# A change to a kernel

A Trainium2 kernel in Tile. Each change is traced through the code before it is run; then its result is given, and at the end why.

## The inputs

The reference program's inputs, by name, type and shape:

~~~text
L0_attn_hidden_states: float32 [8, 256, 256]
L0_attn_Wq: float32 [256, 256]
L0_attn_Wk: float32 [64, 256]
L0_attn_Wv: float32 [64, 256]
L0_attn_Wo: float32 [256, 256]
L0_ffn_gate_w: float32 [16, 256]
L0_ffn_expert_bias: float32 [16]
L0_ffn_w1: float32 [16, 256, 176]
L0_ffn_w2: float32 [16, 176, 256]
L0_ffn_w3: float32 [16, 256, 176]
L0_ffn_sw1: float32 [256, 352]
L0_ffn_sw2: float32 [352, 256]
L0_ffn_sw3: float32 [256, 352]
L0_c: float32 [8, 256]
L0_wmod: float32 [256, 1536]
~~~

## The kernel

This version passes the check below.

~~~python
import math
from contextlib import ExitStack
import concourse.bass as bass
import concourse.tile as tile
from concourse import mybir
from concourse.masks import make_identity
from concourse._compat import with_exitstack
F32 = mybir.dt.float32
AF = mybir.ActivationFunctionType
ALU = mybir.AluOpType
AX = mybir.AxisListType
PSUM = bass.MemoryType.PSUM
P = 128
B, S, HID = 8, 256, 256
NT = S // P
NK = HID // P
H, KV, D = 8, 2, 32
REP = H // KV
NH = H + 2 * KV
SW = 64
SCALAR = 256.0
QK_EPS = 1e-6
LN_EPS = 1e-5
SOFTCAP = 30.0
E, INTER, NSH = 16, 176, 2
TOPK, G, TOPK_G = 4, 4, 2
EG = E // G
NE = E + NSH
FF = NE * INTER
NFC = (FF + P - 1) // P
GRP = 4
NGRP = (NFC + GRP - 1) // GRP
@with_exitstack
def kernel_body(
    ctx: ExitStack,
    tc: tile.TileContext,
    x_in: bass.AP,
    wqkvT: bass.AP,
    woT: bass.AP,
    gate_wT: bass.AP,
    expert_bias: bass.AP,
    w1: bass.AP,
    w2: bass.AP,
    w3: bass.AP,
    sw1: bass.AP,
    sw2: bass.AP,
    sw3: bass.AP,
    c_in: bass.AP,
    wmod: bass.AP,
    rope: bass.AP,
    out: bass.AP,
):
    nc = tc.nc
    const = ctx.enter_context(tc.tile_pool(name="const", bufs=1))
    keep = ctx.enter_context(tc.tile_pool(name="keep", bufs=B))
    c_sb = const.tile([B, HID], F32)
    nc.sync.dma_start(out=c_sb, in_=c_in)
    xs = []
    for b in range(B):
        xs.append(keep.tile([P, NT, HID], F32, tag="x", name=f"x_{b}"))
    def load_x(b):
        nc.sync.dma_start(out=xs[b], in_=x_in[b].rearrange("(t p) d -> p t d", p=P))
    load_x(0)
    mctx = ctx.enter_context(ExitStack())
    mp = mctx.enter_context(tc.tile_pool(name="modw", bufs=1))
    mps = mctx.enter_context(tc.tile_pool(name="modps", bufs=2, space=PSUM))
    wmod_sb = mp.tile([P, NK, 6 * HID], F32)
    nc.sync.dma_start(out=wmod_sb, in_=wmod.rearrange("(k p) n -> p k n", p=P))
    wqkv_sb = const.tile([P, NK, NH * D], F32)
    nc.sync.dma_start(out=wqkv_sb, in_=wqkvT.rearrange("(k p) n -> p k n", p=P))
    rope_sb = const.tile([P, NT, 2, D], F32)
    nc.sync.dma_start(out=rope_sb, in_=rope.rearrange("(t p) a d -> p t a d", p=P))
    load_x(1)
    wo_sb = const.tile([P, NK, HID], F32)
    nc.sync.dma_start(out=wo_sb, in_=woT.rearrange("(k p) n -> p k n", p=P))
    gw_sb = const.tile([P, NK, E], F32)
    nc.sync.dma_start(out=gw_sb, in_=gate_wT.rearrange("(k p) n -> p k n", p=P))
    bias_sb = const.tile([P, E], F32)
    nc.sync.dma_start(
        out=bias_sb,
        in_=expert_bias.rearrange("(o e) -> o e", o=1).to_broadcast([P, E]),
    )
    for b in range(2, B):
        load_x(b)
    w13_sb = const.tile([P, NK, NE, 2 * INTER], F32)
    w2_sb = const.tile([P, NFC, HID], F32)
    for e0 in range(0, E, EG):
        for half, w in enumerate((w1, w3)):
            for k in range(NK):
                nc.sync.dma_start(
                    out=w13_sb[:, k, e0 : e0 + EG, half * INTER : (half + 1) * INTER],
                    in_=w[e0 : e0 + EG, k * P : (k + 1) * P, :].rearrange("e p h -> p e h"),
                )
    for half, w in enumerate((sw1, sw3)):
        for k in range(NK):
            nc.sync.dma_start(
                out=w13_sb[:, k, E:NE, half * INTER : (half + 1) * INTER],
                in_=w[k * P : (k + 1) * P, :].rearrange("p (s h) -> p s h", s=NSH),
            )
    n_routed = E * INTER // P
    n_shared = NSH * INTER // P
    tail = NSH * INTER - n_shared * P
    w2_rows = w2.rearrange("e h d -> (e h) d")
    for c0 in range(0, n_routed, n_routed // 2):
        c1 = c0 + n_routed // 2
        nc.sync.dma_start(
            out=w2_sb[:, c0:c1, :],
            in_=w2_rows[c0 * P : c1 * P, :].rearrange("(c p) d -> p c d", p=P),
        )
    nc.sync.dma_start(
        out=w2_sb[:, n_routed : n_routed + n_shared, :],
        in_=sw2[0 : n_shared * P, :].rearrange("(c p) d -> p c d", p=P),
    )
    nc.sync.dma_start(out=w2_sb[:tail, NFC - 1, :], in_=sw2[n_shared * P :, :])
    ident = const.tile([P, P], F32)
    make_identity(nc, ident)
    nhalf = const.tile([P, NT * NH], F32)
    nc.gpsimd.memset(nhalf, -0.5)
    cap = const.tile([P, S + P], F32)
    nc.gpsimd.memset(cap, 1.0)
    nc.gpsimd.affine_select(
        out=cap[:, 0:S], in_=cap[:, 0:S], compare_op=ALU.is_ge, fill=-1.0,
        base=0, pattern=[[1, S]], channel_multiplier=-1,
    )
    nc.gpsimd.affine_select(
        out=cap[:, 0:S], in_=cap[:, 0:S], compare_op=ALU.is_ge, fill=-1.0,
        base=SW - 1, pattern=[[-1, S]], channel_multiplier=1,
    )
    nc.gpsimd.tensor_copy(cap[:, S : S + P], cap[:, 0:P])
    pmask = const.tile([P, P], F32)
    nc.gpsimd.memset(pmask, -1.0)
    nc.scalar.activation(pmask, pmask, AF.Exp, scale=SOFTCAP)
    lowG = const.tile([P, G, G], F32)
    lowE = const.tile([P, E, E], F32)
    for low, n in ((lowG, G), (lowE, E)):
        nc.gpsimd.memset(low, 1.0)
        nc.gpsimd.affine_select(
            out=low, in_=low, compare_op=ALU.is_gt, fill=0.0,
            base=0, pattern=[[1, n], [-1, n]], channel_multiplier=0,
        )
    pick = const.tile([B, B, P], F32)
    nc.vector.tensor_copy(pick, ident[0:B, 0:B].unsqueeze(2).to_broadcast([B, B, P]))
    gates = const.tile([B, 2, HID], F32)
    modT = const.tile([P, 4, NK, B], F32)
    mod_sb = mp.tile([B, 6, HID], F32)
    sig = mp.tile([B, HID], F32)
    nc.scalar.activation(sig, c_sb, AF.Exp, scale=-1.0)
    nc.vector.tensor_scalar(sig, sig, 1.0, None, ALU.add)
    nc.vector.reciprocal(sig, sig)
    sc = mp.tile([B, HID], F32)
    nc.vector.tensor_tensor(sc, c_sb, sig, ALU.mult)
    pt = mps.tile([P, NK, B], F32, tag="pt", name="scT_ps")
    for k in range(NK):
        nc.tensor.transpose(pt[:, k, :], sc[:, k * P : (k + 1) * P], ident[:B, :B])
    scT = mp.tile([P, NK, B], F32)
    nc.vector.tensor_copy(scT, pt)
    mod_flat = mod_sb.rearrange("p a d -> p (a d)")
    for n in range(3):
        pm = mps.tile([B, 512], F32, tag="pm", name=f"mod_ps_{n}")
        for k in range(NK):
            nc.tensor.matmul(
                out=pm,
                lhsT=scT[:, k, :],
                rhs=wmod_sb[:, k, n * 512 : (n + 1) * 512],
                start=(k == 0),
                stop=(k == NK - 1),
            )
        nc.vector.tensor_copy(mod_flat[:, n * 512 : (n + 1) * 512], pm)
    for a in (1, 4):
        nc.vector.tensor_scalar(mod_sb[:, a, :], mod_sb[:, a, :], 1.0, None, ALU.add)
    pt2 = mps.tile([P, 4, NK, B], F32, tag="pt", name="modT_ps")
    for i, a in enumerate((0, 1, 3, 4)):
        for k in range(NK):
            nc.tensor.transpose(
                pt2[:, i, k, :], mod_sb[:, a, k * P : (k + 1) * P], ident[:B, :B]
            )
    nc.vector.tensor_copy(modT, pt2)
    for i, a in enumerate((2, 5)):
        g = mod_sb[:, a, :]
        sgn = mp.tile([B, HID], F32, tag="sgn", name=f"sgn_{i}")
        nc.vector.tensor_scalar(sgn, g, 0.0, 2.0, ALU.is_ge, ALU.mult)
        mag = mp.tile([B, HID], F32, tag="mag", name=f"mag_{i}")
        nc.vector.scalar_tensor_tensor(mag, g, -1.0, g, ALU.mult, ALU.max)
        nc.vector.tensor_scalar(mag, mag, 0.25, None, ALU.max)
        nc.vector.scalar_tensor_tensor(gates[:, i, :], sgn, -1.0, mag, ALU.add, ALU.mult)
    mctx.close()
    gbs, h2Ts, cws = [], [], []
    with ExitStack() as actx:
        wk = actx.enter_context(tc.tile_pool(name="wk", bufs=2))
        prob = actx.enter_context(tc.tile_pool(name="prob", bufs=3))
        ps_m = actx.enter_context(tc.tile_pool(name="ps_m", bufs=3, space=PSUM))
        ps_s = actx.enter_context(tc.tile_pool(name="ps_s", bufs=2, space=PSUM))
        ps_o = actx.enter_context(tc.tile_pool(name="ps_o", bufs=1, space=PSUM))
        def misc(name):
            return ps_m.tile([P, 512], F32, tag="mm", name=name)
        def layernorm(src, name):
            st = wk.tile([P, NT, 6], F32, tag="ln_st", name=f"st_{name}")
            mv = wk.tile([P, NT, 2], F32, tag="ln_mv", name=f"mv_{name}")
            for t in range(NT):
                nc.vector.bn_stats(st[:, t, :], src[:, t, :])
                nc.vector.bn_aggr(mv[:, t, :], st[:, t, :])
            rs = wk.tile([P, NT, 1], F32, tag="ln_rs", name=f"rs_{name}")
            nc.vector.tensor_scalar(rs, mv[:, :, 1:2], LN_EPS, None, ALU.add)
            nc.gpsimd.tensor_tensor(rs[:, :, 0], rs[:, :, 0], nhalf[:, 0:NT], ALU.pow)
            xn = wk.tile([P, NT, HID], F32, tag="xn", name=f"xn_{name}")
            for t in range(NT):
                nc.vector.tensor_scalar(
                    xn[:, t, :], src[:, t, :], mv[:, t, 0:1], rs[:, t, :],
                    ALU.subtract, ALU.mult,
                )
            return xn
        def transposed(src, name):
            pt = misc(f"pt_{name}").rearrange("p (k s) -> p k s", k=NK)
            for k in range(NK):
                for t in range(NT):
                    nc.tensor.transpose(
                        pt[:, k, t * P : (t + 1) * P], src[:, t, k * P : (k + 1) * P], ident
                    )
            return pt
        def modulate(dst, pt, i, b):
            nc.vector.tensor_scalar(
                dst[:, 0, :], pt[:, 0, :], modT[:, i + 1, 0, b : b + 1],
                modT[:, i, 0, b : b + 1], ALU.mult, ALU.add,
            )
            nc.scalar.activation(
                dst[:, 1, :], pt[:, 1, :], AF.Identity,
                bias=modT[:, i, 1, b : b + 1], scale=modT[:, i + 1, 1, b : b + 1],
            )
        st1, st2, st3 = {}, {}, {}
        def qkv_stage(b):
            xn = layernorm(xs[b], f"a{b}")
            pt = transposed(xn, f"a{b}")
            hT = wk.tile([P, NK, S], F32, tag="hT", name=f"hT_{b}")
            modulate(hT, pt, 0, b)
            raw = wk.tile([P, NT, H + KV, D], F32, tag="raw", name=f"raw_{b}")
            r = wk.tile([P, NT, NH, D], F32, tag="r", name=f"r_{b}")
            for t in range(NT):
                pq = misc(f"pq_{b}_{t}")
                for k in range(NK):
                    nc.tensor.matmul(
                        out=pq[:, 0 : NH * D],
                        lhsT=hT[:, k, t * P : (t + 1) * P],
                        rhs=wqkv_sb[:, k, :],
                        start=(k == 0),
                        stop=(k == NK - 1),
                    )
                pqh = pq[:, 0 : NH * D].rearrange("p (h d) -> p h d", d=D)
                nc.scalar.copy(raw[:, t], pqh[:, 0 : H + KV, :])
                nc.scalar.copy(r[:, t, H + KV : NH, :], pqh[:, H + KV : NH, :])
            rot = wk.tile([P, NT, H + KV, D], F32, tag="scr", name=f"rot_{b}")
            hd = D // 2
            for t in range(NT):
                shape = [P, H + KV, D]
                nc.gpsimd.tensor_tensor(
                    r[:, t, 0 : H + KV, :], raw[:, t],
                    rope_sb[:, t, 0, :].unsqueeze(1).to_broadcast(shape), ALU.mult,
                )
            for lo, hi in ((0, hd), (hd, 0)):
                nc.vector.tensor_tensor(
                    rot[:, :, :, lo : lo + hd], raw[:, :, :, hi : hi + hd],
                    rope_sb[:, :, 1, lo : lo + hd].unsqueeze(2)
                    .to_broadcast([P, NT, H + KV, hd]),
                    ALU.mult,
                )
            nc.vector.tensor_tensor(
                r[:, :, 0 : H + KV, :], r[:, :, 0 : H + KV, :], rot, ALU.add
            )
            rf = r.rearrange("p t h d -> p (t h) d")
            n = NT * NH
            mean = wk.tile([P, n], F32, tag="mean", name=f"mean_{b}")
            nc.vector.tensor_reduce(mean, rf, AX.X, ALU.add)
            nc.vector.tensor_scalar(mean, mean, 1.0 / D, None, ALU.mult)
            nc.vector.tensor_tensor(
                rf, rf, mean.unsqueeze(2).to_broadcast([P, n, D]), ALU.subtract
            )
            sq = wk.tile([P, n, D], F32, tag="scr", name=f"sq_{b}")
            nc.scalar.activation(sq, rf, AF.Square)
            rstd = wk.tile([P, NT, NH], F32, tag="rstd", name=f"rstd_{b}")
            rstdf = rstd.rearrange("p t h -> p (t h)")
            nc.vector.tensor_reduce(rstdf, sq, AX.X, ALU.add)
            nc.vector.tensor_scalar(rstdf, rstdf, 1.0 / D, QK_EPS, ALU.mult, ALU.add)
            nc.gpsimd.tensor_tensor(rstdf, rstdf, nhalf, ALU.pow)
            qn = wk.tile([P, NT, H, D], F32, tag="qn", name=f"qn_{b}")
            nc.vector.tensor_tensor(
                qn, r[:, :, 0:H, :],
                rstd[:, :, 0:H].unsqueeze(3).to_broadcast([P, NT, H, D]), ALU.mult,
            )
            kn = wk.tile([P, NT, KV, REP, D], F32, tag="kn", name=f"kn_{b}")
            for t in range(NT):
                shape = [P, KV, REP, D]
                nc.gpsimd.tensor_tensor(
                    kn[:, t],
                    r[:, t, H : H + KV, :].unsqueeze(2).to_broadcast(shape),
                    rstd[:, t, H : H + KV].unsqueeze(2).unsqueeze(3).to_broadcast(shape),
                    ALU.mult,
                )
            va = wk.tile([P, NT, KV, D + 1], F32, tag="va", name=f"va_{b}", bufs=3)
            nc.gpsimd.memset(va[:, :, :, D : D + 1], 1.0)
            nc.vector.tensor_tensor(
                va[:, :, :, 0:D], r[:, :, H + KV : NH, :],
                rstd[:, :, H + KV : NH].unsqueeze(3).to_broadcast([P, NT, KV, D]), ALU.mult,
            )
            st1[b] = (qn, kn, va)
        def qk_transpose_stage(b):
            qn, kn, va = st1.pop(b)
            qT = wk.tile([P, NK, S], F32, tag="qT", name=f"qT_{b}")
            kT = wk.tile([P, KV, S], F32, tag="kT", name=f"kT_{b}")
            pt = transposed(qn.rearrange("p t h d -> p t (h d)"), f"q{b}")
            nc.scalar.copy(qT, pt)
            pt = transposed(kn.rearrange("p t g r d -> p t (g r d)"), f"k{b}")
            nc.vector.tensor_copy(kT, pt)
            st2[b] = (qT, kT, va)
        def attention_stage(b):
            qT, kT, va = st2.pop(b)
            at = wk.tile([P, NT, H, D], F32, tag="at", name=f"at_{b}")
            scale = SCALAR / math.sqrt(D) / SOFTCAP
            probs, outs = {}, {}
            def scores(pr):
                c = 2 * pr // REP
                ps = ps_s.tile([P, 2, 512], F32, tag="sc", name=f"sc_{b}_{pr}")
                for j in range(2):
                    r0 = ((2 * pr + j) % REP) * D
                    rows = slice(r0, r0 + D)
                    nc.tensor.matmul(
                        out=ps[:, j, 0:S], lhsT=kT[rows, c, 0:P], rhs=qT[rows, c, :],
                        start=True, stop=True,
                    )
                    nc.tensor.matmul(
                        out=ps[:, j, S : S + P], lhsT=kT[rows, c, P:S], rhs=qT[rows, c, P:S],
                        start=True, stop=True,
                    )
                th = prob.tile([P, 2, S + P], F32, tag="th", name=f"th_{b}_{pr}")
                nc.scalar.activation(th, ps[:, :, 0 : S + P], AF.Tanh, scale=scale)
                nc.vector.tensor_tensor(
                    th, th, cap.unsqueeze(1).to_broadcast([P, 2, S + P]), ALU.min
                )
                nc.scalar.activation(th, th, AF.Exp, scale=SOFTCAP)
                probs[pr] = th
            def values(pr):
                pe = probs.pop(pr)
                c = 2 * pr // REP
                if c not in outs:
                    outs[c] = ps_o.tile([P, NT, REP, 64], F32, tag="o", name=f"o_{b}_{c}")
                po = outs[c]
                for j in range(2):
                    i = (2 * pr + j) % REP
                    for t, blocks in enumerate(
                        (
                            (pe[:, j, 0:P], pmask),
                            (pe[:, j, P:S], pe[:, j, S : S + P]),
                        )
                    ):
                        for kb, lhsT in enumerate(blocks):
                            nc.tensor.matmul(
                                out=po[:, t, i, 0 : D + 1], lhsT=lhsT, rhs=va[:, kb, c, :],
                                start=(kb == 0), stop=(kb == NT - 1),
                            )
                if (2 * pr + 2) % REP == 0:
                    rec = wk.tile([P, NT, REP], F32, tag="rec", name=f"rec_{b}_{c}")
                    nc.vector.reciprocal(rec, po[:, :, :, D])
                    nc.vector.tensor_tensor(
                        at[:, :, c * REP : (c + 1) * REP, :], po[:, :, :, 0:D],
                        rec.unsqueeze(3).to_broadcast([P, NT, REP, D]), ALU.mult,
                    )
            npr = H // 2
            for pr in range(npr + 1):
                if pr < npr:
                    scores(pr)
                if pr >= 1:
                    values(pr - 1)
            st3[b] = at
        def project_stage(b):
            at = st3.pop(b)
            pg = misc(f"pg_{b}")
            nc.tensor.matmul(
                out=pg, lhsT=pick[:, b, :], rhs=gates.rearrange("p a d -> p (a d)"),
                start=True, stop=True,
            )
            ga = wk.tile([P, HID], F32, tag="ga", name=f"ga_{b}")
            gb = keep.tile([P, HID], F32, tag="gb", name=f"gb_{b}")
            nc.scalar.copy(ga, pg[:, 0:HID])
            nc.scalar.copy(gb, pg[:, HID : 2 * HID])
            pt = transposed(at.rearrange("p t h d -> p t (h d)"), f"o{b}")
            aT = wk.tile([P, NK, S], F32, tag="aT", name=f"aT_{b}")
            nc.scalar.copy(aT, pt)
            pw = misc(f"pw_{b}").rearrange("p (t d) -> p t d", t=NT)
            for t in range(NT):
                for k in range(NK):
                    nc.tensor.matmul(
                        out=pw[:, t, :], lhsT=aT[:, k, t * P : (t + 1) * P], rhs=wo_sb[:, k, :],
                        start=(k == 0), stop=(k == NK - 1),
                    )
            ao = wk.tile([P, NT, HID], F32, tag="ao", name=f"ao_{b}")
            nc.vector.tensor_tensor(
                ao, pw, ga.unsqueeze(1).to_broadcast([P, NT, HID]), ALU.mult
            )
            nc.gpsimd.tensor_tensor(xs[b], xs[b], ao, ALU.add)
            gbs.append(gb)
            st3[b] = layernorm(xs[b], f"f{b}")
        def route_stage(b):
            pt = transposed(st3.pop(b), f"f{b}")
            h2T = keep.tile([P, NK, S], F32, tag="h2T", name=f"h2T_{b}")
            modulate(h2T, pt, 2, b)
            h2Ts.append(h2T)
            pr = misc(f"pr_{b}")[:, 0 : NT * E].rearrange("p (t e) -> p t e", t=NT)
            for t in range(NT):
                for k in range(NK):
                    nc.tensor.matmul(
                        out=pr[:, t, :], lhsT=h2T[:, k, t * P : (t + 1) * P], rhs=gw_sb[:, k, :],
                        start=(k == 0), stop=(k == NK - 1),
                    )
            def small(shape, tag, bufs=2):
                return wk.tile(shape, F32, tag=tag, name=f"{tag}_{b}", bufs=bufs)
            sg = small([P, NT, E], "sg")
            nc.scalar.activation(sg, pr, AF.Exp, scale=-1.0)
            nc.vector.tensor_scalar(sg, sg, 1.0, None, ALU.add)
            nc.vector.reciprocal(sg, sg)
            sb = small([P, NT, E], "sb")
            nc.vector.tensor_tensor(
                sb, sg, bias_sb.unsqueeze(1).to_broadcast([P, NT, E]), ALU.add
            )
            gs = small([P, NT, G], "gs")
            nc.vector.tensor_reduce(
                gs, sb.rearrange("p t (g e) -> p t g e", g=G), AX.X, ALU.max
            )
            def beaten(v, n, low, tag):
                shape = [P, NT, n, n]
                mine = v.unsqueeze(3).to_broadcast(shape)
                other = v.unsqueeze(2).to_broadcast(shape)
                gt = small(shape, f"gt{tag}", 1)
                nc.vector.tensor_tensor(gt, other, mine, ALU.is_gt)
                eq = small(shape, f"eq{tag}", 1)
                nc.vector.tensor_tensor(eq, other, mine, ALU.is_equal)
                for t in range(NT):
                    nc.gpsimd.tensor_tensor(eq[:, t], eq[:, t], low, ALU.mult)
                nc.vector.tensor_tensor(gt, gt, eq, ALU.add)
                return gt
            gtg = beaten(gs, G, lowG, "g")
            rg = small([P, NT, G], "rg")
            nc.vector.tensor_reduce(rg, gtg, AX.X, ALU.add)
            gm = small([P, NT, G, EG], "gm")
            nc.vector.tensor_scalar(
                gm, rg.unsqueeze(3).to_broadcast([P, NT, G, EG]), float(TOPK_G), None, ALU.is_lt
            )
            gmf = gm.rearrange("p t g e -> p t (g e)")
            gte = beaten(sb, E, lowE, "e")
            nc.vector.tensor_tensor(
                gte, gte, gmf.unsqueeze(2).to_broadcast([P, NT, E, E]), ALU.mult
            )
            re = small([P, NT, E], "re")
            nc.vector.tensor_reduce(re, gte, AX.X, ALU.add)
            nc.vector.scalar_tensor_tensor(re, re, float(TOPK), gmf, ALU.is_lt, ALU.mult)
            nc.vector.tensor_tensor(re, re, sg, ALU.mult)
            ws = small([P, NT], "ws")
            nc.vector.tensor_reduce(ws, re, AX.X, ALU.add)
            nc.vector.reciprocal(ws, ws)
            cw = keep.tile([P, NT, NE], F32, tag="cw", name=f"cw_{b}")
            nc.gpsimd.memset(cw[:, :, E:NE], 1.0)
            nc.vector.tensor_tensor(
                cw[:, :, 0:E], re, ws.unsqueeze(2).to_broadcast([P, NT, E]), ALU.mult
            )
            cws.append(cw)
        for s in range(B + 2):
            if 0 <= s - 1 < B:
                qk_transpose_stage(s - 1)
            if s < B:
                qkv_stage(s)
            if 0 <= s - 2 < B:
                project_stage(s - 2)
            if 0 <= s - 1 < B:
                attention_stage(s - 1)
            if 0 <= s - 2 < B:
                route_stage(s - 2)
    hp = ctx.enter_context(tc.tile_pool(name="hp", bufs=2))
    sp = ctx.enter_context(tc.tile_pool(name="sp", bufs=3))
    ps_u = ctx.enter_context(tc.tile_pool(name="ps_u", bufs=3, space=PSUM))
    ps_t = ctx.enter_context(tc.tile_pool(name="ps_t", bufs=2, space=PSUM))
    ps_y = ctx.enter_context(tc.tile_pool(name="ps_y", bufs=2, space=PSUM))
    hs, hTs, ys = {}, {}, {}
    def up(u, e):
        b, t = divmod(u, NT)
        if e == 0:
            hs[u] = hp.tile([P, FF], F32, tag="h", name=f"h_{u}")
        pu = ps_u.tile([P, 512], F32, tag="u", name=f"u_{u}_{e}")
        for k in range(NK):
            nc.tensor.matmul(
                out=pu[:, 0 : 2 * INTER],
                lhsT=h2Ts[b][:, k, t * P : (t + 1) * P],
                rhs=w13_sb[:, k, e, :],
                start=(k == 0), stop=(k == NK - 1),
            )
        si = sp.tile([P, INTER], F32, tag="si", name=f"si_{u}_{e}")
        nc.scalar.activation(si, pu[:, 0:INTER], AF.Silu)
        nc.vector.scalar_tensor_tensor(
            hs[u][:, e * INTER : (e + 1) * INTER], si, cws[b][:, t, e : e + 1],
            pu[:, INTER : 2 * INTER], ALU.mult, ALU.mult,
        )
    def chunks(g):
        return [(i, c, min(P, FF - c * P)) for i, c in enumerate(range(g * GRP, min(NFC, (g + 1) * GRP)))]
    def turn(u, g):
        pt = ps_t.tile([P, GRP, P], F32, tag="t", name=f"t_{u}_{g}")
        hT = sp.tile([P, GRP, P], F32, tag="ht", name=f"ht_{u}_{g}")
        for i, c, n in chunks(g):
            nc.tensor.transpose(pt[:n, i, :], hs[u][:, c * P : c * P + n], ident)
        last = chunks(g)
        n = last[0][2]
        dst, src = hT[:n, 0 : len(last), :], pt[:n, 0 : len(last), :]
        if g % 2 == 0:
            nc.vector.tensor_copy(dst, src)
        else:
            nc.scalar.copy(dst, src)
        hTs[u, g] = hT
    def down(u, g):
        b, t = divmod(u, NT)
        if g == 0:
            ys[u] = ps_y.tile([P, 512], F32, tag="y", name=f"y_{u}")
        y = ys[u]
        hT = hTs.pop((u, g))
        for i, c, n in chunks(g):
            nc.tensor.matmul(
                out=y[:, 0:HID], lhsT=hT[:n, i, :], rhs=w2_sb[:n, c, :],
                start=(c == 0), stop=(c == NFC - 1),
            )
        if g == NGRP - 1:
            o = sp.tile([P, HID], F32, tag="o", name=f"out_{u}")
            nc.vector.tensor_tensor(o, y[:, 0:HID], gbs[b], ALU.mult)
            nc.gpsimd.tensor_tensor(o, o, xs[b][:, t, :], ALU.add)
            nc.sync.dma_start(out=out[b, t * P : (t + 1) * P, :], in_=o)
    todo = {}
    nu = B * NT
    for u in range(nu):
        for g in range(NGRP):
            done = u * NE + (min(FF, (g + 1) * GRP * P) - 1) // INTER
            todo.setdefault(done + 2, []).append((turn, u, g))
            todo.setdefault(done + 3, []).append((down, u, g))
    for i in range(nu * NE + 4):
        if i < nu * NE:
            up(*divmod(i, NE))
        for f, u, g in todo.pop(i, ()):
            f(u, g)
    assert not todo
def _rope_tables(np):
    inv = np.float32(1.0) / np.power(
        np.float32(1000000.0), np.arange(0, D, 2, dtype=np.float32) / np.float32(D)
    ).astype(np.float32)
    freqs = np.arange(S, dtype=np.float32)[:, None] * inv[None, :]
    cos, sin = np.cos(freqs), np.sin(freqs)
    return np.stack(
        [np.concatenate([cos, cos], -1), np.concatenate([-sin, sin], -1)], axis=1
    ).astype(np.float32)
def kernel(**inputs):
    import numpy as _np
    import concourse.bacc as _bacc
    import concourse.tile as _tile
    from concourse import mybir as _mybir
    from concourse.bass_utils import run_bass_kernel_spmd as _run
    a = {k: _np.asarray(v) for k, v in inputs.items()}
    feeds = [
        ("x", a["L0_attn_hidden_states"]),
        (
            "wqkvT",
            _np.concatenate([a["L0_attn_Wq"], a["L0_attn_Wk"], a["L0_attn_Wv"]], axis=0).T,
        ),
        ("woT", a["L0_attn_Wo"].T),
        ("gate_wT", a["L0_ffn_gate_w"].T),
        ("expert_bias", a["L0_ffn_expert_bias"]),
        ("w1", a["L0_ffn_w1"]),
        ("w2", a["L0_ffn_w2"]),
        ("w3", a["L0_ffn_w3"]),
        ("sw1", a["L0_ffn_sw1"]),
        ("sw2", a["L0_ffn_sw2"]),
        ("sw3", a["L0_ffn_sw3"]),
        ("c", a["L0_c"]),
        ("wmod", a["L0_wmod"]),
        ("rope", _rope_tables(_np)),
    ]
    nc = _bacc.Bacc("TRN2", target_bir_lowering=False, num_devices=1)
    arrays, args = {}, []
    for name, v in feeds:
        v = _np.ascontiguousarray(v)
        arrays[f"in_{name}_dram"] = v
        args.append(
            nc.dram_tensor(
                f"in_{name}_dram", v.shape, _mybir.dt.from_np(v.dtype), kind="ExternalInput"
            ).ap()
        )
    args.append(nc.dram_tensor("out_0_dram", (B, S, HID), F32, kind="ExternalOutput").ap())
    with _tile.TileContext(nc) as tc:
        kernel_body(tc, *args)
    r = _run(nc, [arrays], core_ids=[0])
    return r.results[0]["out_0_dram"]
~~~

## The check

Each version is built for the chip and then run in the instruction-level simulator with its race detector on. The run must end, and the outputs must be finite and agree with the reference within bounds. A version can fail by a data race, a semaphore race, a deadlock, NaN or inf, wrong values, a read of memory that it has not written, or a refusal by the build. The simulator fills memory that was never written with NaN and refuses most reads of bytes that still belong to an earlier tile. Tile gives a tile its slot at its first write; tiles of one tag take their slots in the order in which the code first writes them, while other ready work may be reordered; a deadlock over slots is found when the kernel is built.

## Change 1, to the kernel above

~~~diff
--- before.py
+++ after.py
@@ -188,8 +188,8 @@
     with ExitStack() as actx:
         wk = actx.enter_context(tc.tile_pool(name="wk", bufs=2))
         prob = actx.enter_context(tc.tile_pool(name="prob", bufs=3))
-        ps_m = actx.enter_context(tc.tile_pool(name="ps_m", bufs=3, space=PSUM))
-        ps_s = actx.enter_context(tc.tile_pool(name="ps_s", bufs=2, space=PSUM))
+        ps_m = actx.enter_context(tc.tile_pool(name="ps_m", bufs=4, space=PSUM))
+        ps_s = actx.enter_context(tc.tile_pool(name="ps_s", bufs=1, space=PSUM))
         ps_o = actx.enter_context(tc.tile_pool(name="ps_o", bufs=1, space=PSUM))
         def misc(name):
             return ps_m.tile([P, 512], F32, tag="mm", name=name)
@@ -314,7 +314,7 @@
             qT, kT, va = st2.pop(b)
             at = wk.tile([P, NT, H, D], F32, tag="at", name=f"at_{b}")
             scale = SCALAR / math.sqrt(D) / SOFTCAP
-            probs, outs = {}, {}
+            probs, sums = {}, {}
             def scores(pr):
                 c = 2 * pr // REP
                 ps = ps_s.tile([P, 2, 512], F32, tag="sc", name=f"sc_{b}_{pr}")
@@ -339,35 +339,45 @@
             def values(pr):
                 pe = probs.pop(pr)
                 c = 2 * pr // REP
-                if c not in outs:
-                    outs[c] = ps_o.tile([P, NT, REP, 64], F32, tag="o", name=f"o_{b}_{c}")
-                po = outs[c]
-                for j in range(2):
-                    i = (2 * pr + j) % REP
-                    for t, blocks in enumerate(
-                        (
-                            (pe[:, j, 0:P], pmask),
-                            (pe[:, j, P:S], pe[:, j, S : S + P]),
+                pv = ps_o.tile([D + 1, 2, S], F32, tag="pv", name=f"pv_{b}_{pr}")
+                nc.tensor.matmul(
+                    out=pv, lhsT=va[:, 0, c, :], rhs=pe[:, :, 0:S], start=True, stop=False
+                )
+                nc.tensor.matmul(
+                    out=pv[:, :, P:S], lhsT=va[:, 1, c, :], rhs=pe[:, :, S : S + P],
+                    start=False, stop=False,
+                )
+                nc.tensor.matmul(
+                    out=pv[:, :, 0:P], lhsT=va[:, 1, c, :],
+                    rhs=pmask.unsqueeze(1).to_broadcast([P, 2, P]),
+                    start=False, stop=True,
+                )
+                vs = prob.tile([D + 1, 2, S], F32, tag="vs", name=f"vs_{b}_{pr}", bufs=2)
+                nc.scalar.copy(vs, pv)
+                sums[pr] = vs
+            def normalise(pr):
+                vs = sums.pop(pr)
+                po = ps_o.tile([P, NT, 2, 64], F32, tag="po", name=f"po_{b}_{pr}")
+                for t in range(NT):
+                    for j in range(2):
+                        nc.tensor.transpose(
+                            po[:, t, j, 0 : D + 1], vs[:, j, t * P : (t + 1) * P],
+                            ident[: D + 1, : D + 1],
                         )
-                    ):
-                        for kb, lhsT in enumerate(blocks):
-                            nc.tensor.matmul(
-                                out=po[:, t, i, 0 : D + 1], lhsT=lhsT, rhs=va[:, kb, c, :],
-                                start=(kb == 0), stop=(kb == NT - 1),
-                            )
-                if (2 * pr + 2) % REP == 0:
-                    rec = wk.tile([P, NT, REP], F32, tag="rec", name=f"rec_{b}_{c}")
-                    nc.vector.reciprocal(rec, po[:, :, :, D])
-                    nc.vector.tensor_tensor(
-                        at[:, :, c * REP : (c + 1) * REP, :], po[:, :, :, 0:D],
-                        rec.unsqueeze(3).to_broadcast([P, NT, REP, D]), ALU.mult,
-                    )
+                rec = wk.tile([P, NT, 2], F32, tag="rec", name=f"rec_{b}_{pr}")
+                nc.vector.reciprocal(rec, po[:, :, :, D])
+                nc.vector.tensor_tensor(
+                    at[:, :, 2 * pr : 2 * pr + 2, :], po[:, :, :, 0:D],
+                    rec.unsqueeze(3).to_broadcast([P, NT, 2, D]), ALU.mult,
+                )
             npr = H // 2
-            for pr in range(npr + 1):
+            for pr in range(npr + 2):
                 if pr < npr:
                     scores(pr)
-                if pr >= 1:
+                if 0 <= pr - 1 < npr:
                     values(pr - 1)
+                if pr >= 2:
+                    normalise(pr - 2)
             st3[b] = at
         def project_stage(b):
             at = st3.pop(b)
~~~

### Trace

1. The diff, in order.
- Pools: `ps_m` goes from 3 to 4 slots and `ps_s` from 2 to 1.
- Dictionaries: `outs` becomes `sums`.
- `values`: the per-head matmuls into tag `"o"` go. Three matmuls write a new PSUM tile `pv` [33, 2, 256], and a ScalarE copy moves it to a new SBUF tile `vs`, tag `"vs"`, `bufs=2`, in pool `prob`.
- `normalise`: four transposes go into a new PSUM tile `po` [128, 2, 2, 64]. `rec` shrinks to [P, NT, 2], and two VectorE operations write two heads of `at`.
- Loop: `npr + 2` trips instead of `npr + 1`.

2. PSUM space. `ps_m` has 4 slots of 512*4 = 2048 B, so 4 banks. `ps_s` has one slot of 2*512*4 = 4096 B, so 2 banks. `ps_o` has tag `"pv"` at 2*256*4 = 2048 B, 1 bank, and tag `"po"` at 2*2*64*4 = 1024 B padded to 1 bank. The total is 4+2+1+1 = 8, and 8 banks exist. `mctx.close()` has already released `modps`. PSUM fits exactly.

3. Do the three matmuls compute the same sums? `lhsT=va[:, 0, c, :]` is [128, 33]. `rhs=pe[:, :, 0:S]` is [128, 2, 256], 512 columns, and `pv` is 33 partitions by 512 columns in one bank. `scores` puts keys 0..127 by queries 0..255 in columns 0:S, and keys 128..255 by queries 128..255 in columns S:S+P. The second matmul adds `pe[:, :, S : S + P]` with `va[:, 1]` into `pv[:, :, P:S]`. The third adds the constant `pmask` into `pv[:, :, 0:P]`. These are the same four block products as the removed code, with the denominator in row 32 from the ones column.

4. Written bits. The first matmul has `start=True` over all 512 columns of the bank, clearing and setting bits across both touched quadrants. The next two have `start=False` and find every bit set, so they add. The columns P:S never see `stop=True`; the Trainium skill's PSUM page says that the last-matmul flag has no observable effect on hardware. No other group shares the bank. The sums are complete when `nc.scalar.copy(vs, pv)` reads, because Tile orders that copy after all three writers.

5. Operand legality. `pmask.unsqueeze(1).to_broadcast([P, 2, P])` has dim 0 over partitions, then steps 0 and 1, and it is only read. Outputs at step 256, count 2, then 128 contiguous stay in one bank. The copy reads fp32 PSUM into fp32 SBUF on ScalarE. The transposes read `vs[:, j, t * P : (t + 1) * P]`, 33 by 128, with `ident[: D + 1, : D + 1]` 33 by 33, and write [128, 33]. Both VectorE operations take one PSUM input. All of these are permitted.

6. Names and indices. For pr = 0 the heads are 0 and 1, c = 0, and `at[:, :, 0:2, :]` is written. For pr = 2 they are 4 and 5, with c = 4//4 = 1. For pr = 3, `at[:, :, 6:8, :]` is written. The loop runs pr = 0..5: scores at 0..3, values at 1..4, normalise at 2..5. All eight heads of `at` are filled before `st3[b] = at`. Columns 33..63 of `po` stay unwritten, and the reads take only `0:D` and `D`.

7. Can the single slots form a cycle? `po` 0 is first written after `vs` 0, and is released by `reciprocal` and `tensor_tensor`. `pv` 1 needs only the copy of `pv` 0. `vs` has two slots; in trip 3, `values(2)` writes `vs` 2 while `vs` 1 is still live, and `vs` 0 was consumed by trip 2's `normalise(0)`. `sc` 1 waits only for the Tanh read of `sc` 0. `th` has 3 slots with at most two live. Each wait points to earlier work, so this gives serialization only.

8. SBUF space. `prob` grows by 2*2048 = 4096 B per partition. Does the whole still fit? `const`: 1024+3072+512+2048+128+64+50688+25600+512+96+1536+512+64+1024+4096+2048+256 = 93280. `keep`, 8 slots: x 2048, gb 1024, h2T 2048, cw 144; that is 5264*8 = 42112. The running total is 135392.

9. `wk`, two-slot tags: xn, hT, qn, kn, qT, kT, at, aT and ao are 9*2048 = 18432. With raw 2560, r 3072, scr 3072 and ga 1024 that is 28160. The small ones are ln_st 48, ln_mv 16, ln_rs 8, mean 96, rstd 96, rec 16, sg 128, sb 128, gs 32, rg 32, gm 128, re 128 and ws 8, giving 864. Two slots give 58048. `va` is 528*3 = 1584. The one-slot `gt`/`eq` tags are 128+128+2048+2048 = 4352. `wk` is 63984.

10. `prob` is 3*3072 + 2*2048 = 13312. The raw total is 135392+63984+13312 = 212688 B. The Trainium skill's SBUF page leaves 224 − 16 = 208 KiB, or 212992 B, after the descriptor scratch. The raw sum is only 304 B below it.

11. Step 10 omits padding. Slots are padded to 32 B per partition. cw 144→160 adds 16*8 = 128. ln_st adds 16, ln_mv 16, ln_rs 24, rec 16 and ws 24, which is 96*2 = 192. `va` 528→544 adds 48. The padding is 368 B, so the total is 213056 B, 64 B over 212992. The version before had 213056 − 4096 = 208960 B, which fits, in agreement with its pass. Any constants held outside the pools would worsen the excess.

12. Can anything relieve this? `modw` is already closed at that point. `hp` and `sp` open only after `actx` exits. `const`, `keep`, `wk` and `prob` are live together, so nothing closes the gap.

13. Weighing. The arithmetic, accumulation bits, PSUM banks and slot order hold. The one fault found is the SBUF total, which passes the usable size by 64 B once slots are padded, and it would be met at build time before any instruction runs. The margin is tiny and depends on the exact padding and reserve, so the forecast is a refusal for lack of space, with a real chance of a pass.

Verdict before the run: the build refuses it (chance of passing: 35 in 100).

### Result

The version was refused by the build.

~~~text
ValueError: Not enough space for pool "prob" with 13 kb per partition, max_allocated=0 in MemoryType.SB. There was 12.78125 kb per partition left
  Pool allocated at kernel.py:190
  line 599, in kernel: kernel_body(tc, *args)
~~~

## Trying a fix

Step 11 found it. The message's 13 kb is step 10's 13312 B for `prob`; the 12.78125 kb left is 13088 B. The shortage is thus 224 B, not 64. Giving `ga` one slot returns 1024 B and keeps both slots of `vs`.

~~~diff
--- before.py
+++ after.py
@@ -387,5 +387,5 @@
                 start=True, stop=True,
             )
-            ga = wk.tile([P, HID], F32, tag="ga", name=f"ga_{b}")
+            ga = wk.tile([P, HID], F32, tag="ga", name=f"ga_{b}", bufs=1)
             gb = keep.tile([P, HID], F32, tag="gb", name=f"gb_{b}")
             nc.scalar.copy(ga, pg[:, 0:HID])
~~~

`wk` shrinks by 1024 B, so `prob` finds 14112 B for its 13312 B, with 800 B over. The single `ga` slot cannot deadlock: each `ga` is last read by the `ao` multiply of its own `project_stage`, before the next one is written. What remains is a fault hidden so far, most likely in the `pv` group, whose columns `P:S` never see `stop=True`, or in bounds on values. A pass is likely. Chance of passing: 87 in 100.

The patched version passed the check.

The pass confirms that the shortage was the only fault the check meets, and that the `pv` group's values hold in the simulator; the patched version was not run on a chip. The patch cures the fault and keeps the whole change. It gives up one overlap: the next batch's copy into `ga` must wait for this batch's `ao` multiply. One slot for `aT`, 2048 B, is another place, untried here.

## Why change 1 failed

The deciding rule is the message's: a pool must fit whole in what the open pools leave. A tile takes its free size on every partition, so `vs` costs 4096 B although it uses only 33. Before the change, `prob` held three `th` slots, 9216 B, and 3872 B stayed spare; `rec` pads to 32 B before and after.

On a chip. The build refuses this version, so no program exists and nothing reaches a chip.

The trace in hindsight. The forecast was right. Steps 8 to 12 decided it: the added 4096 B, the pool sums, the 32 B padding and the four pools live together.

Step 11 is false in the margin, "64 B over 212992": the true excess is 224 B. Step 13 repeats it with "passes the usable size by 64 B". Step 11 did warn that constants outside the pools would worsen the excess; whether they make up the 160 B of difference is not shown.

The result settles step 13's doubt whether the version fits, but not the exact padding and reserve. The patched version's pass supports steps 2 to 7 in the simulator, since those lines are unchanged.

To carry over. When a change adds a tile or a slot to a pool in a nearly full SBUF, sum every pool open together in bytes, with each slot padded to 32 B and the full free size charged even for a tile of 33 partitions. A few hundred bytes decide such a case, so a raw sum just under the limit does not show a fit.
